# Semaphore credits and a per-pair hand-back in the attention head-pair loop and the expert loop

A Trainium2 kernel in raw Bass, reviewed for correctness before it was run.

## The reference

~~~python
import numpy as np
import jax
import jax.numpy as jnp
def _softmax(x, axis=-1):
    return jax.nn.softmax(x, axis=axis)
def _gelu(x):
    return jax.nn.gelu(x, approximate=True)
def _silu(x):
    return jax.nn.silu(x)
def _sigmoid(x):
    return jax.nn.sigmoid(x)
def _layernorm(x, axis=-1, eps=1e-05):
    m = jnp.mean(x, axis=axis, keepdims=True)
    v = jnp.var(x, axis=axis, keepdims=True)
    return (x - m) / jnp.sqrt(v + eps)
def _scatter_add(tgt, idx, src, axis=0):
    return tgt.at[idx].add(src)
def _segment_sum(src, seg, n):
    return jax.ops.segment_sum(src, seg, n)
kernel_name = 'mk_xattn_ffn_d2_seqx_r8_e0d516'
def setup_inputs(seed: int=0):
    np.random.seed(seed)
    _w = jnp.asarray
    def _rec_inputs():
        import jax
        import jax.numpy as jnp
        _rk = jax.random.key(seed)
        x = 0.000341 + 1 * jax.random.normal(jax.random.fold_in(_rk, 1), (16, 128, 256), jnp.float32)
        _lenS = 128 - jax.random.randint(jax.random.fold_in(_rk, 7), (16,), 0, max(1, 128 // 4) + 1, jnp.int32)
        _lenS2 = 128 - jax.random.randint(jax.random.fold_in(_rk, 8), (16,), 0, max(1, 128 // 4) + 1, jnp.int32)
        _ctx_2048P = jax.random.normal(jax.random.fold_in(_rk, 11), (16, 16, 256), jnp.float32)
        _ctx_2048c = jax.random.dirichlet(jax.random.fold_in(_rk, 511), 0.3 * jnp.ones((16,), jnp.float32), (16, 128))
        _ctx_2048t = jnp.einsum('bsk,bkd->bsd', _ctx_2048c, _ctx_2048P)
        _ctx_2048t = _ctx_2048t * jax.lax.rsqrt(jnp.mean(jnp.square(_ctx_2048t)) + 1e-12) * 0.953939
        ctx_2048 = -1.47943e-05 + 1.00017 * (_ctx_2048t + 0.3 * jax.random.normal(jax.random.fold_in(_rk, 611), (16, 128, 256), jnp.float32))
        return (x, ctx_2048)
    x, ctx_2048 = _rec_inputs()
    def _L0_xattn_setup():
        import jax, jax.numpy as jnp
        import numpy as np
        def _wkv(time_decay, time_first, k, v):
            w = -jnp.exp(time_decay)
            u = time_first
            B, T, C = k.shape
            aa = jnp.zeros((B, C), dtype=k.dtype)
            bb = jnp.zeros((B, C), dtype=k.dtype)
            pp = jnp.full((B, C), -1e+38, dtype=k.dtype)
            def step(carry, kv_t):
                aa, bb, pp = carry
                kt, vt = kv_t
                ww = u + kt
                q = jnp.maximum(pp, ww)
                e1 = jnp.exp(pp - q)
                e2 = jnp.exp(ww - q)
                y_t = (e1 * aa + e2 * vt) / (e1 * bb + e2)
                ww2 = pp + w
                q2 = jnp.maximum(ww2, kt)
                e1b = jnp.exp(ww2 - q2)
                e2b = jnp.exp(kt - q2)
                new_carry = (e1b * aa + e2b * vt, e1b * bb + e2b, q2)
                return (new_carry, y_t)
            ks = jnp.transpose(k, (1, 0, 2))
            vs = jnp.transpose(v, (1, 0, 2))
            _, ys = jax.lax.scan(step, (aa, bb, pp), (ks, vs))
            return jnp.transpose(ys, (1, 0, 2))
        key = jax.random.key(seed)
        k1, k2, k3, k4 = jax.random.split(key, 4)
        B, T, C = (8, 128, 256)
        return {'batch_size': B, 'seq_len': T, 'embedding_dim': C, 'time_decay': jax.random.normal(k1, (C,), dtype=jnp.float32), 'time_first': jax.random.normal(k2, (C,), dtype=jnp.float32), 'k': jax.random.normal(k3, (B, T, C), dtype=jnp.float32), 'v': jax.random.normal(k4, (B, T, C), dtype=jnp.float32)}
    _L0_xattn_all = _L0_xattn_setup()
    _L0_xattn_in = {k: v for k, v in _L0_xattn_all.items() if k in ('time_decay', 'time_first')}
    del _L0_xattn_all
    def _L0_ffn_setup():
        import jax, jax.numpy as jnp
        import numpy as np
        B, T, D = (2, 128, 256)
        H, K, DK = (4, 8, 64)
        E = 2048
        NK = 128
        key = jax.random.key(seed)
        k1, k2, k3, k4, k5 = jax.random.split(key, 5)
        x = jax.random.normal(k1, (B, T, D), dtype=jnp.float32)
        Wq = jax.random.normal(k2, (D, 2 * H * DK), dtype=jnp.float32) * 0.02
        keys = jax.random.normal(k3, (H, NK, 2, DK), dtype=jnp.float32) * 0.02
        e_down = jax.random.normal(k4, (E, D), dtype=jnp.float32) * 0.01
        e_up = jax.random.normal(k5, (E, D), dtype=jnp.float32) * 0.01
        return {'x': x, 'Wq': Wq, 'keys': keys, 'e_down': e_down, 'e_up': e_up}
    _L0_ffn_all = _L0_ffn_setup()
    _L0_ffn_in = {k: v for k, v in _L0_ffn_all.items() if k in ('Wq', 'keys', 'e_down', 'e_up')}
    del _L0_ffn_all
    def _L1_xattn_setup():
        import jax, jax.numpy as jnp
        import numpy as np
        D_MODEL = 256
        NUM_HEADS = 16
        HEAD_DIM = D_MODEL // NUM_HEADS
        def _fq_sym(x, axis):
            s = jnp.max(jnp.abs(x), axis=axis, keepdims=True) / 127.0
            s = jnp.maximum(s, 1e-08)
            q = jnp.clip(jnp.round(x / s), -127.0, 127.0) * s
            return x + jax.lax.stop_gradient(q - x)
        def _fq_unsigned(x, axis):
            s = jnp.max(x, axis=axis, keepdims=True) / 255.0
            s = jnp.maximum(s, 1e-08)
            q = jnp.clip(jnp.round(x / s), 0.0, 255.0) * s
            return x + jax.lax.stop_gradient(q - x)
        key = jax.random.key(seed)
        ks = jax.random.split(key, 8)
        B, N, M, C = (2, 256, 64, D_MODEL)
        return {'x': jax.random.normal(ks[0], (B, N, C), jnp.float32), 'cond': jax.random.normal(ks[1], (B, M, C), jnp.float32), 'Wq': jax.random.normal(ks[2], (C, C), jnp.float32) * 0.02, 'bq': jnp.zeros((C,), jnp.float32), 'Wkv': jax.random.normal(ks[3], (C, 2 * C), jnp.float32) * 0.02, 'bkv': jnp.zeros((2 * C,), jnp.float32), 'Wp': jax.random.normal(ks[4], (C, C), jnp.float32) * 0.02, 'bp': jnp.zeros((C,), jnp.float32)}
    _L1_xattn_all = _L1_xattn_setup()
    _L1_xattn_in = {k: v for k, v in _L1_xattn_all.items() if k in ('Wq', 'bq', 'Wkv', 'bkv', 'Wp', 'bp')}
    del _L1_xattn_all
    def _L1_ffn_setup():
        import jax, jax.numpy as jnp
        import numpy as np
        TOP_K = 4
        key = jax.random.key(seed)
        ks = jax.random.split(key, 8)
        B, S, H = (1, 128, 256)
        E, I = (60, 176)
        I_SH = 704
        s = 0.02
        return {'hidden_states': jax.random.normal(ks[0], (B, S, H), jnp.float32), 'gate_w': jax.random.normal(ks[1], (E, H), jnp.float32) * s, 'shared_gate_w': jax.random.normal(ks[2], (1, H), jnp.float32) * s, 'w13': jax.random.normal(ks[3], (E, 2 * I, H), jnp.float32) * s, 'w2': jax.random.normal(ks[4], (E, H, I), jnp.float32) * s, 'se_gate_up_w': jax.random.normal(ks[5], (2 * I_SH, H), jnp.float32) * s, 'se_down_w': jax.random.normal(ks[6], (H, I_SH), jnp.float32) * s}
    _L1_ffn_all = _L1_ffn_setup()
    _L1_ffn_in = {k: v for k, v in _L1_ffn_all.items() if k in ('gate_w', 'shared_gate_w', 'w13', 'w2', 'se_gate_up_w', 'se_down_w')}
    del _L1_ffn_all
    return {'x': x, 'ctx_2048': ctx_2048, 'L0_xattn_time_decay': _L0_xattn_in['time_decay'], 'L0_xattn_time_first': _L0_xattn_in['time_first'], 'L0_ffn_Wq': _L0_ffn_in['Wq'], 'L0_ffn_keys': _L0_ffn_in['keys'], 'L0_ffn_e_down': _L0_ffn_in['e_down'], 'L0_ffn_e_up': _L0_ffn_in['e_up'], 'L1_xattn_Wq': _L1_xattn_in['Wq'], 'L1_xattn_bq': _L1_xattn_in['bq'], 'L1_xattn_Wkv': _L1_xattn_in['Wkv'], 'L1_xattn_bkv': _L1_xattn_in['bkv'], 'L1_xattn_Wp': _L1_xattn_in['Wp'], 'L1_xattn_bp': _L1_xattn_in['bp'], 'L1_ffn_gate_w': _L1_ffn_in['gate_w'], 'L1_ffn_shared_gate_w': _L1_ffn_in['shared_gate_w'], 'L1_ffn_w13': _L1_ffn_in['w13'], 'L1_ffn_w2': _L1_ffn_in['w2'], 'L1_ffn_se_gate_up_w': _L1_ffn_in['se_gate_up_w'], 'L1_ffn_se_down_w': _L1_ffn_in['se_down_w']}
def reference(x, ctx_2048, L0_xattn_time_decay, L0_xattn_time_first, L0_ffn_Wq, L0_ffn_keys, L0_ffn_e_down, L0_ffn_e_up, L1_xattn_Wq, L1_xattn_bq, L1_xattn_Wkv, L1_xattn_bkv, L1_xattn_Wp, L1_xattn_bp, L1_ffn_gate_w, L1_ffn_shared_gate_w, L1_ffn_w13, L1_ffn_w2, L1_ffn_se_gate_up_w, L1_ffn_se_down_w):
    import jax
    import jax.numpy as jnp
    def _L0_xattn_ref(batch_size, seq_len, embedding_dim, time_decay, time_first, k, v):
        import jax, jax.numpy as jnp
        import numpy as np
        def _wkv(time_decay, time_first, k, v):
            w = -jnp.exp(time_decay)
            u = time_first
            B, T, C = k.shape
            aa = jnp.zeros((B, C), dtype=k.dtype)
            bb = jnp.zeros((B, C), dtype=k.dtype)
            pp = jnp.full((B, C), -1e+38, dtype=k.dtype)
            def step(carry, kv_t):
                aa, bb, pp = carry
                kt, vt = kv_t
                ww = u + kt
                q = jnp.maximum(pp, ww)
                e1 = jnp.exp(pp - q)
                e2 = jnp.exp(ww - q)
                y_t = (e1 * aa + e2 * vt) / (e1 * bb + e2)
                ww2 = pp + w
                q2 = jnp.maximum(ww2, kt)
                e1b = jnp.exp(ww2 - q2)
                e2b = jnp.exp(kt - q2)
                new_carry = (e1b * aa + e2b * vt, e1b * bb + e2b, q2)
                return (new_carry, y_t)
            ks = jnp.transpose(k, (1, 0, 2))
            vs = jnp.transpose(v, (1, 0, 2))
            _, ys = jax.lax.scan(step, (aa, bb, pp), (ks, vs))
            return jnp.transpose(ys, (1, 0, 2))
        assert seq_len <= 128
        return _wkv(time_decay, time_first, k, v)
    def _L0_ffn_ref(x, Wq, keys, e_down, e_up):
        import jax, jax.numpy as jnp
        import numpy as np
        B, T, D = (2, 128, 256)
        H, K, DK = (4, 8, 64)
        E = 2048
        NK = 128
        b, t, d = x.shape
        q = (x @ Wq).reshape(b, t, H, 2, DK)
        q1, q2 = (q[..., 0, :], q[..., 1, :])
        sim1 = jnp.einsum('bthd,hkd->bthk', q1, keys[:, :, 0, :])
        sim2 = jnp.einsum('bthd,hkd->bthk', q2, keys[:, :, 1, :])
        s1, i1 = jax.lax.top_k(sim1, K)
        s2, i2 = jax.lax.top_k(sim2, K)
        all_scores = (s1[..., :, None] + s2[..., None, :]).reshape(b, t, H, K * K)
        all_indices = (i1[..., :, None] * NK + i2[..., None, :]).reshape(b, t, H, K * K)
        final_scores, pk_idx = jax.lax.top_k(all_scores, K)
        final_indices = jnp.take_along_axis(all_indices, pk_idx, axis=-1)
        w_down = e_down[final_indices]
        w_up = e_up[final_indices]
        hidden = jnp.einsum('btd,bthkd->bthk', x, w_down)
        hidden = jax.nn.silu(hidden)
        hidden = hidden * jax.nn.relu(final_scores)
        out = jnp.einsum('bthk,bthkd->btd', hidden, w_up)
        return out
    def _L1_xattn_ref(x, cond, Wq, bq, Wkv, bkv, Wp, bp):
        import jax, jax.numpy as jnp
        import numpy as np
        D_MODEL = 256
        NUM_HEADS = 16
        HEAD_DIM = D_MODEL // NUM_HEADS
        def _fq_sym(x, axis):
            s = jnp.max(jnp.abs(x), axis=axis, keepdims=True) / 127.0
            s = jnp.maximum(s, 1e-08)
            q = jnp.clip(jnp.round(x / s), -127.0, 127.0) * s
            return x + jax.lax.stop_gradient(q - x)
        def _fq_unsigned(x, axis):
            s = jnp.max(x, axis=axis, keepdims=True) / 255.0
            s = jnp.maximum(s, 1e-08)
            q = jnp.clip(jnp.round(x / s), 0.0, 255.0) * s
            return x + jax.lax.stop_gradient(q - x)
        B, N, C = x.shape
        H, hd = (NUM_HEADS, HEAD_DIM)
        q = (x @ Wq + bq).reshape(1, B * N, H, hd)
        kv = (cond @ Wkv + bkv).reshape(1, -1, 2, H, hd)
        k, v = (kv[:, :, 0], kv[:, :, 1])
        scale = 1.0 / np.sqrt(hd).astype(np.float32)
        q = jnp.transpose(q * scale, (0, 2, 1, 3))
        k = jnp.transpose(k, (0, 2, 1, 3))
        v = jnp.transpose(v, (0, 2, 1, 3))
        q = _fq_sym(q, axis=-1)
        k = _fq_sym(k, axis=-1)
        v = _fq_sym(v, axis=2)
        attn = jnp.einsum('bhqd,bhkd->bhqk', q, k)
        attn = jax.nn.softmax(attn.astype(jnp.float32), axis=-1)
        attn = _fq_unsigned(attn, axis=-1)
        out = jnp.einsum('bhqk,bhkd->bhqd', attn, v)
        out = jnp.transpose(out, (0, 2, 1, 3)).reshape(B, N, C)
        return out @ Wp + bp
    def _L1_ffn_ref(hidden_states, gate_w, shared_gate_w, w13, w2, se_gate_up_w, se_down_w):
        import jax, jax.numpy as jnp
        import numpy as np
        TOP_K = 4
        orig_shape = hidden_states.shape
        E, H = gate_w.shape
        I = w2.shape[2]
        x = hidden_states.reshape(-1, H)
        M = x.shape[0]
        gu = x @ se_gate_up_w.T
        I_sh = se_down_w.shape[1]
        shared = jax.nn.silu(gu[:, :I_sh]) * gu[:, I_sh:] @ se_down_w.T
        shared = shared * jax.nn.sigmoid(x @ shared_gate_w.T)
        logits = x @ gate_w.T
        probs = jax.nn.softmax(logits.astype(jnp.float32), axis=-1)
        weights, sel = jax.lax.top_k(probs, TOP_K)
        cw = jnp.zeros((M, E), jnp.float32).at[jnp.arange(M)[:, None], sel].add(weights)
        def step(acc, ews):
            w13_e, w2_e, cw_e = ews
            gu_e = x @ w13_e.T
            h = jax.nn.silu(gu_e[:, :I]) * gu_e[:, I:]
            return (acc + cw_e[:, None] * (h @ w2_e.T), None)
        sparse, _ = jax.lax.scan(step, jnp.zeros((M, H), jnp.float32), (w13, w2, cw.T))
        return (shared + sparse).reshape(orig_shape)
    x = x + _L0_xattn_ref(16, 128, 256, L0_xattn_time_decay, L0_xattn_time_first, _layernorm(x, axis=-1), ctx_2048)
    x = x + _L0_ffn_ref(_layernorm(x, axis=-1), L0_ffn_Wq, L0_ffn_keys, L0_ffn_e_down, L0_ffn_e_up)
    x = x + _L1_xattn_ref(_layernorm(x, axis=-1), ctx_2048, L1_xattn_Wq, L1_xattn_bq, L1_xattn_Wkv, L1_xattn_bkv, L1_xattn_Wp, L1_xattn_bp)
    x = x + _L1_ffn_ref(_layernorm(x, axis=-1), L1_ffn_gate_w, L1_ffn_shared_gate_w, L1_ffn_w13, L1_ffn_w2, L1_ffn_se_gate_up_w, L1_ffn_se_down_w)
    return x
_drawn_inputs = setup_inputs
def setup_inputs(seed=0):
    import zlib
    import numpy as np
    out = dict(_drawn_inputs(seed))
    spreads = {'L1_xattn_bq': (0.0, 2.0), 'L1_xattn_bkv': (0.0, 2.0), 'L1_xattn_bp': (0.0, 0.8)}
    factors = {'L0_ffn_Wq': 8.0,
     'L0_ffn_keys': 8.0,
     'L0_ffn_e_down': 8.0,
     'L0_ffn_e_up': 8.0,
     'L1_xattn_Wq': 8.0,
     'L1_xattn_Wkv': 5.461,
     'L1_ffn_gate_w': 8.0,
     'L1_ffn_shared_gate_w': 21.647,
     'L1_ffn_w13': 8.0,
     'L1_ffn_w2': 8.0,
     'L1_ffn_se_gate_up_w': 5.168,
     'L1_ffn_se_down_w': 5.153}
    for name, (base, spread) in spreads.items():
        noise = np.random.default_rng([zlib.crc32(name.encode()), seed]).standard_normal(out[name].shape)
        drawn = base * np.exp(spread * noise) if base else spread * noise
        out[name] = jnp.asarray(drawn.astype(out[name].dtype))
    for name, factor in factors.items():
        out[name] = (out[name] * factor).astype(out[name].dtype)
    return out
~~~

## The kernel before

This version passed the check below.

Parts that the change does not touch are left out, as marked.

~~~python
import concourse.bass as bass
from concourse import mybir
from contextlib import ExitStack
F32 = mybir.dt.float32
BF16 = mybir.dt.bfloat16
U32 = mybir.dt.uint32
ALU = mybir.AluOpType
ACT = mybir.ActivationFunctionType
AX = mybir.AxisListType
P = 128
BATCH, SEQ, DIM = 16, 128, 256
TILES = BATCH * SEQ // P
TOKENS = TILES * P
CH = DIM // P
EPS = 1e-5
ROUND = 12582912.0
BLK = 512
BLKS = TOKENS // BLK
PK_HEADS, PK_KEYS, PK_TOP, PK_DK = 4, 128, 8, 64
PK_EXPERTS = 2048
PK_ROWS = PK_EXPERTS // P
HEADS, HD = 16, 16
LN255 = 5.541263545158426
MOE, INTER, SH_INTER, MOE_TOP = 60, 176, 704, 4
SHARED = SH_INTER // INTER
EXPERTS = MOE + SHARED
REST = INTER - P
UPCOLS = 2 * P + 64 + REST
# ... lines 29 to 64 left out
def stage_recurrence(nc, ctx, sem, sb, ps, g):
# ... lines 66 to 85 left out
    with nc.Block() as block:
# ... lines 87 to 92 left out
        @block.gpsimd
        def _(pool):
            nc.gpsimd.memset(ident[:, :], 0.0).then_inc(pool_ms, 1)
            pool.wait_ge(pool_ms, 1)
            nc.gpsimd.affine_select(out=ident[:, :], in_=ident[:, :], compare_op=ALU.not_equal, fill=1.0,
                                    base=0, pattern=[[-1, P]], channel_multiplier=1).then_inc(g["ident_ready"], 1)
            pool.wait_ge(par_ready, 1)
            for c in range(CH):
                if c:
                    pool.wait_ge(scans_done, 2 * c)
                nc.gpsimd.memset(decay[:, :], 1.0).then_inc(pool_ms, 1)
                pool.wait_ge(pool_ms, 3 * c + 2)
                nc.gpsimd.tensor_scalar(decay[:, :], decay[:, :], par[:, 5, c:c + 1], None, ALU.mult).then_inc(pool_ms, 1)
                pool.wait_ge(pool_ms, 3 * c + 3)
                nc.gpsimd.memset(decay[:, :].rearrange("p (b t) -> p b t", t=SEQ)[:, :, 0], 0.0).then_inc(pool_ms, 1)
                pool.wait_ge(pool_ms, 3 * c + 4)
                pool.sem_inc(decay_ready, 1)
                pool.wait_ge(ev_ready, c + 1)
                if c:
                    pool.wait_ge(num_done, c)
                nc.gpsimd.tensor_scalar(cur_v[:, :], ev[:, c, :], par[:, 7, c:c + 1], None, ALU.mult)
                nc.gpsimd.tensor_scalar(cur_k[:, :], ek[:, c, :], par[:, 7, c:c + 1], None, ALU.mult).then_inc(cur_ready, 1)
# ... lines 115 to 174 left out
def stage_product_keys(nc, ctx, sem, sb, ps, g):
# ... lines 176 to 178 left out
    PICKS = PK_HEADS * PK_TOP
    TPG = P // PICKS
    GROUPS = TOKENS // TPG
    GPT = P // TPG
    HALF = GPT // 2
# ... lines 184 to 191 left out
    def first(name, shape, dtype=F32):
        return choice.enter_context(nc.sbuf_tensor(name, shape, dtype))
# ... lines 194 to 207 left out
    scratch = nc.dram_tensor("pk_scratch", (3, TOKENS, PICKS), F32, kind="Internal").ap()
    s = {n: sem("b_" + n) for n in (
        "var std normed transposed evacuated chain w_in wide_in mix_ready mix_copied scored scores_used "
        "packed_ready packed_out rows_in rows_tr groups_ready iotas col_ready row_ready spread down_done act_ready hid_ready "
        "hid_used out_done added pool_chain act_used").split()}
    sc = ctx.enter_context(ExitStack())
    psT = sc.enter_context(nc.psum_tensor("b_psT", [P, 2, BLK], F32))
    psS = sc.enter_context(nc.psum_tensor("b_psS", [P, 2, G8 * PK_KEYS], F32))
    with nc.Block() as block:
# ... lines 217 to 222 left out
        @block.gpsimd
        def _(pool):
            for table, pattern in ((iota8, [[1, PK_TOP]]), (iota128, [[1, P]])):
                nc.gpsimd.iota(table[:, :], pattern, base=0, channel_multiplier=0,
                               allow_small_or_imprecise_dtypes=True).then_inc(s["iotas"], 1)
            nc.gpsimd.iota(rowtab[:, :, :], [[1, PK_ROWS], [0, TPG]], base=0, channel_multiplier=0,
                           allow_small_or_imprecise_dtypes=True).then_inc(s["pool_chain"], 1)
            pool.wait_ge(s["pool_chain"], 1)
            nc.gpsimd.affine_select(out=rowtab[:, :, :], in_=rowtab[:, :, :], compare_op=ALU.is_ge, fill=-1.0,
                                    base=0, pattern=[[0, PK_ROWS], [-PICKS, TPG]], channel_multiplier=1).then_inc(s["pool_chain"], 1)
            pool.wait_ge(s["pool_chain"], 2)
            nc.gpsimd.affine_select(out=rowtab[:, :, :], in_=rowtab[:, :, :], compare_op=ALU.is_ge, fill=-1.0,
                                    base=PICKS - 1, pattern=[[0, PK_ROWS], [PICKS, TPG]], channel_multiplier=-1).then_inc(s["iotas"], 1)
# ... lines 236 to 248 left out
        def _(dve):
# ... lines 250 to 253 left out
            for i in range(TILES):
                if i + 2 < TILES:
                    norm_tile(nc, dve, i + 2, resid, xn, mv, work, s["normed"], s["transposed"])
                dve.wait_ge(s["scored"], i + 1)
                part = psS[:, i % 2, :].rearrange("p (g k) -> p g k", g=G8)
                tv = top_v[:, i % 2, :, :]
# ... lines 260 to 303 left out
        def _(pe):
# ... lines 305 to 310 left out
            for i in range(TILES + 1):
# ... lines 312 to 320 left out
                for n in range(2):
                    for c in range(CH):
                        last = nc.tensor.matmul(psS[:, j % 2, n * BLK:(n + 1) * BLK], xnT[:, c, j * P:(j + 1) * P],
                                                mix[:, c, n * BLK:(n + 1) * BLK], start=(c == 0), stop=(c == CH - 1))
                last.then_inc(s["scored"], 1)
    choice.close()
    rows = sb("pk_rows", [P, 3, GROUPS // P, P])
# ... lines 328 to 334 left out
    psR = sc.enter_context(nc.psum_tensor("b_psR", [P, BLK], F32))
    psD = sc.enter_context(nc.psum_tensor("b_psD", [P, 2, BLK], F32))
    psG = sc.enter_context(nc.psum_tensor("b_psG", [P, GPT, PK_ROWS, TPG], F32))
    psO = sc.enter_context(nc.psum_tensor("b_psO", [P, BLK], F32))
    with nc.Block() as block:
# ... lines 340 to 349 left out
        def _(dve):
# ... lines 351 to 368 left out
            for i in range(TILES):
# ... lines 370 to 374 left out
                if i:
                    dve.wait_ge(s["out_done"], i)
                off = i * P % BLK
                for r in range(PK_ROWS):
                    last = nc.vector.tensor_tensor(hid[:, r, :].rearrange("p (g t) -> p g t", t=TPG), psG[:, :, r, :],
                                                   act_d[:, r, off:off + P].rearrange("p (g t) -> p g t", t=TPG), ALU.mult)
                last.then_inc(s["hid_ready"], 1)
                dve.wait_ge(s["out_done"], i + 1)
                nc.vector.tensor_tensor(resid[:, i, :], psO[:, 0:DIM], resid[:, i, :], ALU.add).then_inc(s["added"], 1)
        @block.gpsimd
        def _(pool):
            pool.wait_ge(s["groups_ready"], 3)
            for n in range(2 * TILES):
                if n >= 2:
                    pool.wait_ge(s["spread"], n - 1)
                g0 = n * HALF
                for k in range(HALF):
# ... lines 392 to 403 left out
        def _(pe):
# ... lines 405 to 412 left out
            for i in range(TILES):
# ... lines 414 to 433 left out
                if i:
                    pe.wait_ge(s["added"], i)
                for r in range(PK_ROWS):
                    last = nc.tensor.matmul(psO[:, 0:DIM], hid[:, r, :], up[:, r, :], start=(r == 0), stop=(r == PK_ROWS - 1))
                last.then_inc(s["out_done"], 1)
    sc.close()
def stage_attention(nc, ctx, sem, sb, ps, g):
    resid, ctxT, xnT, ident, xn = g["resid"], g["ctxT"], g["xnT"], g["ident"], g["xn"]
    stats, mv, work = g["stats"], g["mv"], g["work"]
    PAIRS = HEADS // 2
    K3 = 3 * HD
    PADDED = 64
    identb = sb("c_identb", [P, P], BF16)
    qT = sb("c_qT", [P, PAIRS, TOKENS], BF16)
    kT = sb("c_kT", [P, PAIRS, TOKENS], BF16)
    values = sb("c_values", [P, TILES, DIM], BF16)
    heads_out = sb("c_heads_out", [P, TILES, DIM])
    wp = sb("c_wp", [P, CH, DIM])
    bp = sb("c_bp", [P, DIM])
    v_scale = sb("c_v_scale", [P, CH, 3])
    q_scale = sb("c_q_scale", [P, HEADS, TILES])
    scratch = ctx.enter_context(ExitStack())
    def first(name, shape, dtype=F32):
        return scratch.enter_context(nc.sbuf_tensor(name, shape, dtype))
    wq = first("c_wq", [P, CH, DIM])
    wkv = first("c_wkv", [P, CH, 2 * DIM])
    bq = first("c_bq", [P, 2 * DIM])
    bv = first("c_bv", [P, CH])
    vT = first("c_vT", [P, CH, TOKENS])
    v_int = first("c_v_int", [P, CH, TOKENS], BF16)
    qk = first("c_qk", [P, 2, 2, HEADS, HD])
    amax = first("c_amax", [P, 2, 3, 2, HEADS])
    khat = first("c_khat", [P, 3, HEADS, HD])
    qrows = first("c_qrows", [P, 2, HEADS, PADDED], BF16)
    krows = first("c_krows", [P, 2, HEADS, PADDED], BF16)
    s = {n: sem("c_" + n) for n in (
        "var std normed transposed evacuated chain w_in late_in projected v_mm v_copied v_ready v_tr v_back "
        "rows_ready rows_tr rows_back consts pool_chain qk_free q_loaded scale_neg scored s_taken bias_ready exp_done "
        "rounded p_tr p_back pv_done normalised bchain inverted o_tr o_back out_done added wp_ready scale_ready").split()}
    sc = ctx.enter_context(ExitStack())
    psT = sc.enter_context(nc.psum_tensor("c_psT", [P, 2, BLK], F32))
    psQ = sc.enter_context(nc.psum_tensor("c_psQ", [P, 2, BLK], F32))
    psV = sc.enter_context(nc.psum_tensor("c_psV", [P, 2, BLK], F32))
    psR = sc.enter_context(nc.psum_tensor("c_psR", [P, 2, PAIRS, P], BF16))
    with nc.Block() as block:
        @block.sync
        def _(sp):
            sp.dma_start(wkv[:, :, :], g["wkv_d"].rearrange("(c p) n -> p c n", p=P)).then_inc(s["w_in"], 16)
            sp.dma_start(bv[:, :], g["bv_d"]).then_inc(s["w_in"], 16)
            sp.dma_start(wq[:, :, :], g["wq_d"].rearrange("(c p) n -> p c n", p=P)).then_inc(s["w_in"], 16)
            sp.dma_start(bq[:, 0:DIM], g["bq_d"].to_broadcast([P, DIM])).then_inc(s["w_in"], 16)
            sp.dma_start(bq[:, DIM:], g["bkv_d"][:, 0:DIM].to_broadcast([P, DIM])).then_inc(s["w_in"], 16)
            sp.dma_start(bp[:, :], g["bp_d"].to_broadcast([P, DIM])).then_inc(s["late_in"], 16)
            sp.dma_start(wp[:, :, :], g["wp_d"].rearrange("(c p) n -> p c n", p=P)).then_inc(s["late_in"], 16)
        @block.gpsimd
        def _(pool):
            nc.gpsimd.tensor_copy(identb[:, :], ident[:, :])
            nc.gpsimd.memset(qrows[:, :, :, :], 0.0)
            nc.gpsimd.memset(krows[:, :, :, :], 0.0).then_inc(s["consts"], 1)
        def store_rows(i, act):
            for n, dst in ((2 * i, qT), (2 * i + 1, kT)):
                act.wait_ge(s["rows_tr"], n + 1)
                nc.scalar.activation(dst[:, :, i * P:(i + 1) * P], psR[:, n % 2, :, :], ACT.Copy).then_inc(s["rows_back"], 1)
        @block.scalar
        def _(act):
            act.wait_ge(s["w_in"], 80)
            for n in range(CH * BLKS):
                c, b = n // BLKS, n % BLKS
                act.wait_ge(s["v_mm"], n + 1)
                nc.scalar.activation(vT[:, c, b * BLK:(b + 1) * BLK], psV[:, n % 2, :], ACT.Identity,
                                     bias=bv[:, c:c + 1]).then_inc(s["v_copied"], 1)
            norm_std(nc, act, work, s["var"], s["std"])
            for i in range(TILES):
                act.wait_ge(s["transposed"], i + 1)
                nc.scalar.activation(xnT[:, :, i * P:(i + 1) * P],
                                     psT[:, i % 2, 0:DIM].rearrange("p (c t) -> p c t", c=CH),
                                     ACT.Copy).then_inc(s["evacuated"], 1)
# ... lines 511 to 514 left out
        def _(dve):
# ... lines 516 to 534 left out
            for i in range(TILES):
# ... lines 536 to 557 left out
                for part in range(3):
                    kp = krows[:, u, :, part * HD:(part + 1) * HD]
                    copy = nc.vector.tensor_copy(kp, khat[:, part, :, :])
                    if part == 2:
                        copy.then_inc(s["rows_ready"], 1)
                    else:
                        link(copy)
                        link(nc.vector.tensor_tensor(khat[:, part + 1, :, :], khat[:, part, :, :], kp, ALU.subtract))
# ... lines 566 to 593 left out
                    pe.wait_ge(s["rows_ready"], 2 * i - 2)
                for z in range(2):
                    src, w = ((xnT, wq), (ctxT, wkv))[z]
                    for k in range(CH):
                        last = nc.tensor.matmul(psQ[:, i % 2, z * DIM:(z + 1) * DIM], src[:, k, i * P:(i + 1) * P],
                                                w[:, k, 0:DIM], start=(k == 0), stop=(k == CH - 1))
                last.then_inc(s["projected"], 1)
                if i:
                    rows_of(i - 1)
            rows_of(TILES - 1)
            pe.wait_ge(s["v_ready"], CH)
            for i in range(TILES):
                if i >= 2:
                    pe.wait_ge(s["v_back"], i - 1)
                for c in range(CH):
                    last = nc.tensor.transpose(psV[:, i % 2, 0:P].bitcast(BF16)[:, c * P:(c + 1) * P],
                                               v_int[:, c, i * P:(i + 1) * P], identb[:, :])
                last.then_inc(s["v_tr"], 1)
    sc.close()
    scratch.close()
    qh = sb("c_qh", [P, TOKENS], BF16)
    kh = sb("c_kh", [P, TOKENS], BF16)
    sq = sb("c_sq", [P, 2, TILES, 2])
    scores = sb("c_scores", [P, 2, TOKENS])
    exps = sb("c_exps", [P, 2, TOKENS])
    probs = sb("c_probs", [P, 2, TOKENS], BF16)
    probsT = sb("c_probsT", [P, 2, TILES, P], BF16)
    row = sb("c_row", [P, 4, 6])
    UNITS = 2 * TILES
    HALFW = TOKENS // 2
    TR, PV = 2, 3
    sc = ctx.enter_context(ExitStack())
    psS = sc.enter_context(nc.psum_tensor("c_psS", [P, 2, HALFW], F32))
    psP = sc.enter_context(nc.psum_tensor("c_psP", [P, TILES, P], BF16))
    psO = sc.enter_context(nc.psum_tensor("c_psO", [P, 2, BLK], F32))
    with nc.Block() as block:
        @block.tensor
        def _(pe):
            with pe.Fori(0, PAIRS) as p:
                base = p * UNITS
                pe.wait_ge(s["q_loaded"], p + 1)
                for n in range(UNITS + PV):
                    if n < UNITS:
                        u, i = n // TILES, n % TILES
                        r0 = PADDED * u
                        for half in range(2):
                            pe.wait_ge(s["s_taken"], (base + n) * 2 + half - 1 if n or half else base * 2)
                            for b in range(2):
                                k0 = half * HALFW + b * BLK
                                last = nc.tensor.matmul(psS[:, half, b * BLK:(b + 1) * BLK], qh[r0:r0 + K3, i * P:(i + 1) * P],
                                                        kh[r0:r0 + K3, k0:k0 + BLK],
                                                        start=True, stop=True)
                            last.then_inc(s["scored"], 1)
                    m = n - TR
                    if 0 <= m < UNITS:
                        pe.wait_ge(s["rounded"], base + m + 1)
                        pe.wait_ge(s["p_back"], base + m)
                        for c in range(TILES):
                            last = nc.tensor.transpose(psP[:, c, :], probs[:, m % 2, c * P:(c + 1) * P], identb[:, :])
                        last.then_inc(s["p_tr"], 1)
                    m = n - PV
                    if m >= 0:
                        u = m // TILES
                        pe.wait_ge(s["normalised"], base + m - 1 if m else base)
                        pe.wait_ge(s["p_back"], base + m + 1)
                        for c in range(TILES):
                            last = nc.tensor.matmul(psO[:, m % 2, 0:HD], probsT[:, m % 2, c, :],
                                                    values[:, c, bass.ds((p * 2 + u) * HD, HD)],
                                                    start=(c == 0), stop=(c == TILES - 1))
                        last.then_inc(s["pv_done"], 1)
        @block.gpsimd
        def _(pool):
            with pool.Fori(0, PAIRS) as p:
                base = p * UNITS
                pool.wait_ge(s["scored"], base * 2)
                nc.gpsimd.tensor_copy(qh[:, :], qT[:, bass.ds(p, 1), :].rearrange("p a t -> p (a t)"))
                nc.gpsimd.tensor_copy(kh[:, :], kT[:, bass.ds(p, 1), :].rearrange("p a t -> p (a t)")).then_inc(s["q_loaded"], 1)
                pool.wait_ge(s["exp_done"], base)
                nc.gpsimd.tensor_copy(sq[:, 0, :, :], q_scale[:, bass.ds(p * 2, 2), :].rearrange("p h i -> p i h")).then_inc(s["pool_chain"], 1)
                pool.wait_ge(s["pool_chain"], p + 1)
                pool.sem_inc(s["scale_ready"], 1)
        @block.scalar
        def _(act):
            with act.Fori(0, PAIRS) as p:
                base = p * UNITS
                act.wait_ge(s["scale_ready"], p + 1)
                for n in range(UNITS + TR):
                    if n < UNITS:
                        u, i = n // TILES, n % TILES
                        act.wait_ge(s["bias_ready"], base + n + 1)
                        if n >= 2:
                            act.wait_ge(s["rounded"], base + n - 1)
                        nc.scalar.activation(exps[:, n % 2, :], scores[:, n % 2, :], ACT.Exp, bias=row[:, n % 4, 3:4],
                                             scale=sq[:, 0, i, u:u + 1], accum_out=row[:, n % 4, 4:5]).then_inc(s["exp_done"], 1)
                    m = n - TR
                    if m >= 0:
                        act.wait_ge(s["p_tr"], base + m + 1)
                        if m >= 2:
                            act.wait_ge(s["pv_done"], base + m - 1)
                        nc.scalar.activation(probsT[:, m % 2, :, :], psP[:, :, :], ACT.Copy).then_inc(s["p_back"], 1)
        @block.vector
        def _(dve):
            with dve.Fori(0, PAIRS) as p:
                base = p * UNITS
                dve.wait_ge(s["scale_ready"], p + 1)
                nc.vector.tensor_scalar(sq[:, 1, :, :], sq[:, 0, :, :], -1.0, None, ALU.mult).then_inc(s["scale_neg"], 1)
                dve.wait_ge(s["scale_neg"], p + 1)
                for n in range(UNITS + PV):
                    if n < UNITS:
                        u, i = n // TILES, n % TILES
                        r = row[:, n % 4, :]
                        if n >= 2:
                            dve.wait_ge(s["exp_done"], base + n - 1)
                        for half in range(2):
                            dve.wait_ge(s["scored"], (base + n) * 2 + half + 1)
                            nc.vector.tensor_scalar(scores[:, n % 2, half * HALFW:(half + 1) * HALFW], psS[:, half, :], 0.0, -3.0e38,
                                                    ALU.add, ALU.max, accum_out=r[:, half:half + 1]).then_inc(s["s_taken"], 1)
                        dve.wait_ge(s["s_taken"], (base + n) * 2 + 2)
                        nc.vector.tensor_tensor(r[:, 2:3], r[:, 0:1], r[:, 1:2], ALU.max).then_inc(s["bchain"], 1)
                        dve.wait_ge(s["bchain"], base + n + 1)
                        nc.vector.tensor_scalar(r[:, 3:4], r[:, 2:3], sq[:, 1, i, u:u + 1], LN255, ALU.mult, ALU.add).then_inc(s["bias_ready"], 1)
                    m = n - 1
                    if 0 <= m < UNITS:
                        dve.wait_ge(s["exp_done"], base + m + 1)
                        if m >= 2:
                            dve.wait_ge(s["p_tr"], base + m - 1)
                        nc.vector.tensor_scalar(probs[:, m % 2, :], exps[:, m % 2, :], ROUND, ROUND, ALU.add,
                                                ALU.subtract).then_inc(s["rounded"], 1)
                    m = n - PV
                    if m >= 0:
                        h, i, r = p * 2 + m // TILES, m % TILES, row[:, m % 4, :]
                        nc.vector.reciprocal(r[:, 5:6], r[:, 4:5]).then_inc(s["inverted"], 1)
                        dve.wait_ge(s["inverted"], base + m + 1)
                        dve.wait_ge(s["pv_done"], base + m + 1)
                        nc.vector.tensor_scalar(heads_out[:, i, bass.ds(h * HD, HD)], psO[:, m % 2, 0:HD], r[:, 5:6], None,
                                                ALU.mult).then_inc(s["normalised"], 1)
    sc.close()
    sc = ctx.enter_context(ExitStack())
    oT = sb("c_oT", [P, 2, DIM])
    psT2 = sc.enter_context(nc.psum_tensor("c_psT2", [P, 2, BLK], F32))
    psO2 = sc.enter_context(nc.psum_tensor("c_psO2", [P, 2, BLK], F32))
    with nc.Block() as block:
        @block.tensor
        def _(pe):
            for i in range(TILES + 1):
                if i < TILES:
                    if i >= 2:
                        pe.wait_ge(s["o_back"], i - 1)
                    for c in range(CH):
                        last = nc.tensor.transpose(psT2[:, i % 2, c * P:(c + 1) * P], heads_out[:, i, c * P:(c + 1) * P], ident[:, :])
                    last.then_inc(s["o_tr"], 1)
                if i:
                    j = i - 1
                    pe.wait_ge(s["o_back"], j + 1)
                    if j >= 2:
                        pe.wait_ge(s["added"], j - 1)
                    for c in range(CH):
                        last = nc.tensor.matmul(psO2[:, j % 2, 0:DIM], oT[:, j % 2, c * P:(c + 1) * P], wp[:, c, :],
                                                start=(c == 0), stop=(c == CH - 1))
                    last.then_inc(s["out_done"], 1)
        @block.scalar
        def _(act):
            for i in range(TILES):
                act.wait_ge(s["o_tr"], i + 1)
                if i >= 2:
                    act.wait_ge(s["out_done"], i - 1)
                nc.scalar.activation(oT[:, i % 2, :], psT2[:, i % 2, 0:DIM], ACT.Copy).then_inc(s["o_back"], 1)
        @block.vector
        def _(dve):
            dve.wait_ge(s["late_in"], 32)
            for i in range(TILES):
                nc.vector.tensor_tensor(resid[:, i, :], resid[:, i, :], bp[:, :], ALU.add).then_inc(s["bchain"], 1)
            dve.wait_ge(s["bchain"], PAIRS * UNITS + TILES)
            for i in range(TILES):
                dve.wait_ge(s["out_done"], i + 1)
                nc.vector.tensor_tensor(resid[:, i, :], psO2[:, i % 2, 0:DIM], resid[:, i, :], ALU.add).then_inc(s["added"], 1)
    sc.close()
def stage_experts(nc, ctx, sem, sb, ps, g):
    resid, xnT, ident, xn = g["resid"], g["xnT"], g["ident"], g["xn"]
    stats, mv, work = g["stats"], g["mv"], g["work"]
    LOG = MOE + 1
# ... lines 775 to 788 left out
    s = {n: sem("d_" + n) for n in (
        "var std normed transposed evacuated chain g_in iota logged lready exp_done routed "
        "w0_in w1_in up_done h0_done silu h_ready down_done added sig used0 used1").split()}
    sc = ctx.enter_context(ExitStack())
    psT = sc.enter_context(nc.psum_tensor("d_psT", [P, 2, BLK], F32))
    psL = sc.enter_context(nc.psum_tensor("d_psL", [P, 2, BLK], F32))
    with nc.Block() as block:
# ... lines 796 to 798 left out
        @block.gpsimd
        def _(pool):
            nc.gpsimd.iota(iota[:, :], [[1, MOE]], base=0, channel_multiplier=0,
                           allow_small_or_imprecise_dtypes=True).then_inc(s["iota"], 1)
        @block.scalar
        def _(act):
            norm_std(nc, act, work, s["var"], s["std"])
            for i in range(TILES + 1):
# ... lines 807 to 811 left out
                if i:
                    j, u = i - 1, (i - 1) % 2
                    act.wait_ge(s["lready"], j + 1)
                    nc.scalar.activation(pr[:, u, 0:MOE], logits[:, u, 0:MOE], ACT.Exp, bias=small[:, u, 0:1],
                                         accum_out=small[:, u, 1:2])
                    nc.scalar.activation(pr[:, u, MOE:LOG], logits[:, u, MOE:LOG], ACT.Exp, scale=-1.0).then_inc(s["exp_done"], 1)
        @block.vector
        def _(dve):
# ... lines 820 to 824 left out
            for i in range(TILES):
# ... lines 826 to 830 left out
                nc.vector.tensor_reduce(small[:, u, 0:1], logits[:, u, 0:MOE], AX.X, ALU.max, negate=True).then_inc(s["lready"], 1)
                dve.wait_ge(s["exp_done"], i + 1)
                link(nc.vector.reciprocal(small[:, u, 2:3], small[:, u, 1:2]))
                link(nc.vector.tensor_scalar(pr[:, u, 0:MOE], pr[:, u, 0:MOE], small[:, u, 2:3], None, ALU.mult))
                link(nc.vector.max(top[:, u, :], pr[:, u, 0:MOE]))
                link(nc.vector.max_index(top_i[:, u, :], top[:, u, :], pr[:, u, 0:MOE]))
                link(nc.vector.tensor_copy(top_f[:, u, :], top_i[:, u, :]))
                w = route[:, i, 0:MOE]
                link(nc.vector.tensor_scalar(w, iota[:, :], top_f[:, u, 0:1], top[:, u, 0:1], ALU.is_equal, ALU.mult))
                for k in range(1, MOE_TOP):
                    link(nc.vector.tensor_scalar(term[:, u, :], iota[:, :], top_f[:, u, k:k + 1], top[:, u, k:k + 1],
                                                 ALU.is_equal, ALU.mult))
                    link(nc.vector.tensor_tensor(w, w, term[:, u, :], ALU.add))
                link(nc.vector.tensor_scalar(small[:, u, 3:4], pr[:, u, MOE:LOG], 1.0, None, ALU.add))
                link(nc.vector.reciprocal(small[:, u, 4:5], small[:, u, 3:4]))
                link(nc.vector.tensor_copy(route[:, i, MOE:EXPERTS], small[:, u, 4:5].to_broadcast([P, SHARED])))
        @block.tensor
        def _(pe):
            pe.wait_ge(s["g_in"], 16)
            for i in range(TILES + 1):
                if i < TILES:
                    transpose_tile(nc, pe, i, xn, psT, ident, s["normed"], s["transposed"], s["evacuated"])
                if i:
                    j = i - 1
                    pe.wait_ge(s["evacuated"], j + 1)
                    if j >= 2:
                        pe.wait_ge(s["lready"], j - 1)
                    for c in range(CH):
                        last = nc.tensor.matmul(psL[:, j % 2, 0:LOG], xnT[:, c, j * P:(j + 1) * P], gates[:, c, :],
                                                start=(c == 0), stop=(c == CH - 1))
                    last.then_inc(s["logged"], 1)
    sc.close()
    sc = ctx.enter_context(ExitStack())
    psU = sc.enter_context(nc.psum_tensor("d_psU", [P, 2, 3, BLK], F32))
    psD = sc.enter_context(nc.psum_tensor("d_psD", [P, 2, BLK], F32))
    STEPS = 2 * BLKS
    loads = (s["w0_in"], s["w1_in"])
    with nc.Block() as block:
        @block.sync
        def _(sp):
            with sp.Fori(0, EXPERTS // 2) as e:
                for x in range(2):
                    sp.wait_ge((s["used0"], s["used1"])[x], e)
                    sp.dma_start(w_up[:, x, :, :], g["up13_d"][bass.ds(e * 2 + x, 1), :, :].rearrange("e (c p) n -> p (e c) n", p=P)).then_inc(loads[x], 16)
                    sp.dma_start(w_down[:, x, 0, :], g["w2_d"][bass.ds(e * 2 + x, 1), 0:P, :].rearrange("e i d -> i (e d)")).then_inc(loads[x], 16)
                    sp.dma_start(w_down[0:REST, x, 1, :], g["w2_d"][bass.ds(e * 2 + x, 1), P:INTER, :].rearrange("e i d -> i (e d)")).then_inc(loads[x], 16)
        @block.tensor
        def _(pe):
            with pe.Fori(0, EXPERTS // 2) as e:
                base = e * STEPS
                for n in range(STEPS + 1):
                    if n < STEPS:
                        x, b = n // BLKS, n % BLKS
                        if b == 0:
                            pe.wait_ge(loads[x], (e + 1) * 48)
                        if n >= 2:
                            pe.wait_ge(s["h_ready"], base + n - 1)
                        cols = xnT[:, :, b * BLK:(b + 1) * BLK]
                        for k in range(3):
                            width = P if k < 2 else UPCOLS - 2 * P
                            for c in range(CH):
                                last = nc.tensor.matmul(psU[0:width, n % 2, k, :], w_up[:, x, c, k * P:k * P + width], cols[:, c, :],
                                                        start=(c == 0), stop=(c == CH - 1))
                        last.then_inc(s["up_done"], 1)
                    if n:
                        m = n - 1
                        x, b = m // BLKS, m % BLKS
                        pe.wait_ge(s["h_ready"], base + m + 1)
                        for half in range(2):
                            pe.wait_ge(s["added"], (base + m) * 2 + half - 1 if m or half else base * 2)
                            for j in range(2):
                                t0 = (2 * half + j) * P
                                out = psD[:, half, j * DIM:(j + 1) * DIM]
                                nc.tensor.matmul(out, hidden[:, m % 2, 0, t0:t0 + P], w_down[:, x, 0, :], start=True, stop=False)
                                last = nc.tensor.matmul(out, hidden[0:REST, m % 2, 1, t0:t0 + P], w_down[0:REST, x, 1, :], start=False, stop=True)
                            last.then_inc(s["down_done"], 1)
                        if b == BLKS - 1:
                            pe.wait_ge(s["down_done"], (base + m) * 2 + 2)
                            pe.sem_inc((s["used0"], s["used1"])[x], 1)
        @block.scalar
        def _(act):
            with act.Fori(0, EXPERTS // 2) as e:
                base = e * STEPS
                for n in range(STEPS):
                    act.wait_ge(s["up_done"], base + n + 1)
                    if n >= 2:
                        act.wait_ge(s["h_ready"], base + n - 1)
                    nc.scalar.activation(gate[:, n % 2, 0, :], psU[:, n % 2, 0, :], ACT.Silu)
                    nc.scalar.activation(gate[0:REST, n % 2, 1, :], psU[0:REST, n % 2, 2, :], ACT.Silu).then_inc(s["silu"], 1)
        @block.vector
        def _(dve):
            with dve.Fori(0, EXPERTS // 2) as e:
                base = e * STEPS
                for n in range(STEPS + 1):
                    if n < STEPS:
                        dve.wait_ge(s["silu"], base + n + 1)
                        if n >= 2:
                            dve.wait_ge(s["down_done"], (base + n - 1) * 2)
                        nc.vector.tensor_tensor(hidden[:, n % 2, 0, :], gate[:, n % 2, 0, :], psU[:, n % 2, 1, :], ALU.mult)
                        nc.vector.tensor_tensor(hidden[0:REST, n % 2, 1, :], gate[0:REST, n % 2, 1, :], psU[64:64 + REST, n % 2, 2, :],
                                                ALU.mult).then_inc(s["h_ready"], 1)
                    if n:
                        m = n - 1
                        x, b = m // BLKS, m % BLKS
                        for half in range(2):
                            dve.wait_ge(s["down_done"], (base + m) * 2 + half + 1)
                            for j in range(2):
                                i = b * BLK // P + 2 * half + j
                                last = nc.vector.scalar_tensor_tensor(resid[:, i, :], psD[:, half, j * DIM:(j + 1) * DIM],
                                                                      route[:, i, bass.ds(e * 2 + x, 1)], resid[:, i, :],
                                                                      ALU.mult, ALU.add)
                            last.then_inc(s["added"], 1)
    sc.close()
def stage_store(nc, ctx, sem, sb, ps, g):
# ... lines 945 to 950 left out
def build(nc, arrays, out, stages=4):
    with ExitStack() as ctx:
        def sem(name):
            return ctx.enter_context(nc.semaphore(name))
        def sb(name, shape, dtype=F32):
            return ctx.enter_context(nc.sbuf_tensor(name, shape, dtype))
        def ps(name, shape, dtype=F32):
            return ctx.enter_context(nc.psum_tensor(name, shape, dtype))
# ... lines 959 to 970 left out
        for n, stage in enumerate((stage_recurrence, stage_product_keys, stage_attention, stage_experts)[:stages]):
            with ExitStack() as own:
                def own_sb(name, shape, dtype=F32):
                    return own.enter_context(nc.sbuf_tensor(name, shape, dtype))
                def own_ps(name, shape, dtype=F32):
                    return own.enter_context(nc.psum_tensor(name, shape, dtype))
# ... lines 977 to 1008 left out
def kernel(**inputs):
# ... lines 1010 to 1014 left out
    aps = {n: nc.dram_tensor("in_" + n, a.shape, mybir.dt.from_np(a.dtype), kind="ExternalInput").ap() for n, a in arrays.items()}
    out = nc.dram_tensor("out", (BATCH, SEQ, DIM), F32, kind="ExternalOutput").ap()
# ... lines 1017 to 1020 left out
~~~

## The change

The change reworks the loop semaphores so that no wait inside a runtime loop asks for zero on the first trip. Each of six semaphores that guard a reusable buffer (`s_taken`, `p_back`, `normalised`, `used0`, `used1`, and the experts' `added`) gets one credit before its loop, and every wait on it rises by one. The GPSIMD loader of the attention loop no longer waits on `scored` and `exp_done`. It waits on a new semaphore, `pair_free`, which the Vector engine raises once at the end of each head pair.

~~~diff
--- before.py
+++ after.py
@@ -468,9 +468,9 @@
     krows = first("c_krows", [P, 2, HEADS, PADDED], BF16)
     s = {n: sem("c_" + n) for n in (
         "var std normed transposed evacuated chain w_in late_in projected v_mm v_copied v_ready v_tr v_back "
         "rows_ready rows_tr rows_back consts pool_chain qk_free q_loaded scale_neg scored s_taken bias_ready exp_done "
-        "rounded p_tr p_back pv_done normalised bchain inverted o_tr o_back out_done added wp_ready scale_ready").split()}
+        "rounded p_tr p_back pv_done normalised bchain inverted o_tr o_back out_done added scale_ready pair_free").split()}
     sc = ctx.enter_context(ExitStack())
     psT = sc.enter_context(nc.psum_tensor("c_psT", [P, 2, BLK], F32))
     psQ = sc.enter_context(nc.psum_tensor("c_psQ", [P, 2, BLK], F32))
     psV = sc.enter_context(nc.psum_tensor("c_psV", [P, 2, BLK], F32))
@@ -628,17 +628,19 @@
     psO = sc.enter_context(nc.psum_tensor("c_psO", [P, 2, BLK], F32))
     with nc.Block() as block:
         @block.tensor
         def _(pe):
+            for credited in ("s_taken", "p_back", "normalised"):
+                pe.sem_inc(s[credited], 1)
             with pe.Fori(0, PAIRS) as p:
                 base = p * UNITS
                 pe.wait_ge(s["q_loaded"], p + 1)
                 for n in range(UNITS + PV):
                     if n < UNITS:
                         u, i = n // TILES, n % TILES
                         r0 = PADDED * u
                         for half in range(2):
-                            pe.wait_ge(s["s_taken"], (base + n) * 2 + half - 1 if n or half else base * 2)
+                            pe.wait_ge(s["s_taken"], (base + n) * 2 + half if n or half else base * 2 + 1)
                             for b in range(2):
                                 k0 = half * HALFW + b * BLK
                                 last = nc.tensor.matmul(psS[:, half, b * BLK:(b + 1) * BLK], qh[r0:r0 + K3, i * P:(i + 1) * P],
                                                         kh[r0:r0 + K3, k0:k0 + BLK],
@@ -646,30 +648,29 @@
                             last.then_inc(s["scored"], 1)
                     m = n - TR
                     if 0 <= m < UNITS:
                         pe.wait_ge(s["rounded"], base + m + 1)
-                        pe.wait_ge(s["p_back"], base + m)
+                        pe.wait_ge(s["p_back"], base + m + 1)
                         for c in range(TILES):
                             last = nc.tensor.transpose(psP[:, c, :], probs[:, m % 2, c * P:(c + 1) * P], identb[:, :])
                         last.then_inc(s["p_tr"], 1)
                     m = n - PV
                     if m >= 0:
                         u = m // TILES
-                        pe.wait_ge(s["normalised"], base + m - 1 if m else base)
-                        pe.wait_ge(s["p_back"], base + m + 1)
+                        pe.wait_ge(s["normalised"], base + m if m else base + 1)
+                        pe.wait_ge(s["p_back"], base + m + 2)
                         for c in range(TILES):
                             last = nc.tensor.matmul(psO[:, m % 2, 0:HD], probsT[:, m % 2, c, :],
                                                     values[:, c, bass.ds((p * 2 + u) * HD, HD)],
                                                     start=(c == 0), stop=(c == TILES - 1))
                         last.then_inc(s["pv_done"], 1)
         @block.gpsimd
         def _(pool):
+            pool.sem_inc(s["pair_free"], 1)
             with pool.Fori(0, PAIRS) as p:
-                base = p * UNITS
-                pool.wait_ge(s["scored"], base * 2)
+                pool.wait_ge(s["pair_free"], p + 1)
                 nc.gpsimd.tensor_copy(qh[:, :], qT[:, bass.ds(p, 1), :].rearrange("p a t -> p (a t)"))
                 nc.gpsimd.tensor_copy(kh[:, :], kT[:, bass.ds(p, 1), :].rearrange("p a t -> p (a t)")).then_inc(s["q_loaded"], 1)
-                pool.wait_ge(s["exp_done"], base)
                 nc.gpsimd.tensor_copy(sq[:, 0, :, :], q_scale[:, bass.ds(p * 2, 2), :].rearrange("p h i -> p i h")).then_inc(s["pool_chain"], 1)
                 pool.wait_ge(s["pool_chain"], p + 1)
                 pool.sem_inc(s["scale_ready"], 1)
         @block.scalar
@@ -707,9 +708,9 @@
                         for half in range(2):
                             dve.wait_ge(s["scored"], (base + n) * 2 + half + 1)
                             nc.vector.tensor_scalar(scores[:, n % 2, half * HALFW:(half + 1) * HALFW], psS[:, half, :], 0.0, -3.0e38,
                                                     ALU.add, ALU.max, accum_out=r[:, half:half + 1]).then_inc(s["s_taken"], 1)
-                        dve.wait_ge(s["s_taken"], (base + n) * 2 + 2)
+                        dve.wait_ge(s["s_taken"], (base + n) * 2 + 3)
                         nc.vector.tensor_tensor(r[:, 2:3], r[:, 0:1], r[:, 1:2], ALU.max).then_inc(s["bchain"], 1)
                         dve.wait_ge(s["bchain"], base + n + 1)
                         nc.vector.tensor_scalar(r[:, 3:4], r[:, 2:3], sq[:, 1, i, u:u + 1], LN255, ALU.mult, ALU.add).then_inc(s["bias_ready"], 1)
                     m = n - 1
@@ -726,8 +727,9 @@
                         dve.wait_ge(s["inverted"], base + m + 1)
                         dve.wait_ge(s["pv_done"], base + m + 1)
                         nc.vector.tensor_scalar(heads_out[:, i, bass.ds(h * HD, HD)], psO[:, m % 2, 0:HD], r[:, 5:6], None,
                                                 ALU.mult).then_inc(s["normalised"], 1)
+                dve.sem_inc(s["pair_free"], 1)
     sc.close()
     sc = ctx.enter_context(ExitStack())
     oT = sb("c_oT", [P, 2, DIM])
     psT2 = sc.enter_context(nc.psum_tensor("c_psT2", [P, 2, BLK], F32))
@@ -867,16 +869,19 @@
     loads = (s["w0_in"], s["w1_in"])
     with nc.Block() as block:
         @block.sync
         def _(sp):
+            sp.sem_inc(s["used0"], 1)
+            sp.sem_inc(s["used1"], 1)
             with sp.Fori(0, EXPERTS // 2) as e:
                 for x in range(2):
-                    sp.wait_ge((s["used0"], s["used1"])[x], e)
+                    sp.wait_ge((s["used0"], s["used1"])[x], e + 1)
                     sp.dma_start(w_up[:, x, :, :], g["up13_d"][bass.ds(e * 2 + x, 1), :, :].rearrange("e (c p) n -> p (e c) n", p=P)).then_inc(loads[x], 16)
                     sp.dma_start(w_down[:, x, 0, :], g["w2_d"][bass.ds(e * 2 + x, 1), 0:P, :].rearrange("e i d -> i (e d)")).then_inc(loads[x], 16)
                     sp.dma_start(w_down[0:REST, x, 1, :], g["w2_d"][bass.ds(e * 2 + x, 1), P:INTER, :].rearrange("e i d -> i (e d)")).then_inc(loads[x], 16)
         @block.tensor
         def _(pe):
+            pe.sem_inc(s["added"], 1)
             with pe.Fori(0, EXPERTS // 2) as e:
                 base = e * STEPS
                 for n in range(STEPS + 1):
                     if n < STEPS:
@@ -896,9 +901,9 @@
                         m = n - 1
                         x, b = m // BLKS, m % BLKS
                         pe.wait_ge(s["h_ready"], base + m + 1)
                         for half in range(2):
-                            pe.wait_ge(s["added"], (base + m) * 2 + half - 1 if m or half else base * 2)
+                            pe.wait_ge(s["added"], (base + m) * 2 + half if m or half else base * 2 + 1)
                             for j in range(2):
                                 t0 = (2 * half + j) * P
                                 out = psD[:, half, j * DIM:(j + 1) * DIM]
                                 nc.tensor.matmul(out, hidden[:, m % 2, 0, t0:t0 + P], w_down[:, x, 0, :], start=True, stop=False)
~~~

## The check

The check is the build for the chip, then a run in the instruction-level simulator with its race detector on. The run must end, and the outputs must be finite and agree with the reference within bounds. The ways it can end:

A. it passes
B. a data race: two accesses to the same memory (SBUF, PSUM or DRAM) that nothing orders, a PSUM bank conflict among them
C. a semaphore race: a wait that different increments can meet, or an increment or clear that is not ordered with a wait and can change what the wait sees
D. deadlock or hang: instructions wait on each other for ever, whether the build finds the cycle, the simulator stops, or the run times out
E. NaN or inf turns up in an output or on the way
F. wrong values: finite, but they differ from the reference by more than the check allows
G. a read of memory that was never written or still holds another tile's data, or an access out of bounds
H. the build refuses the kernel: no space, an operand or instruction that the hardware rules do not allow, or a check of the builder such as low-precision accumulation
I. the chip stops the program with an error

## The review, before the run

**1. Pool reload of `qh`, `kh` and `sq[:, 0]` (the only real change of ordering).** Pool now waits only on `pool.wait_ge(s["pair_free"], p + 1)`. DVE raises it by a plain `dve.sem_inc`, which need not wait for DVE instructions still in flight. So it covers only what DVE itself has waited for.
- `qh` and `kh` are read by PE score matmuls. DVE waits on `scored` up to `(base + 31) * 2 + 2`, the last half of the pair, so all those reads are finished.
- `sq[:, 0]` is read by ACT as `scale=`. DVE waits `exp_done >= base + m + 1` for every m up to 31, so all 32 exponentials are finished.
- `sq[:, 0]` is also read by DVE for the negation. DVE waits `scale_neg >= p + 1` before going on.
- The tail of DVE work that may still be in flight writes `heads_out` and reads `psO` and `row`. Pool touches none of these.

Counts: the pool credit makes 1 and trip 0 waits for 1. DVE's increment for trip p-1 makes p+1, which is what trip p waits for. The `sem_inc` sits inside `Fori` and outside the `n` loop, so it fires once per trip.

Deadlock: finishing pair p-1 needs nothing from pool's trip p. PE then blocks on `q_loaded`, ACT and DVE on `scale_ready`, and pool releases all three. Prefetch is lost, which costs only time.

**2. `s_taken`.** With the credit, n=0 waits for `base*2 + 1` on both halves, so all earlier takes are done.
- n=1 half 0 waits for `base*2 + 2`: the credit plus the take of n=0 half 0.
- n=1 half 1 waits for `base*2 + 3`. Each bank pair in `psS` is therefore free before it is rewritten.
- DVE's own wait moved from +2 to `(base + n) * 2 + 3`. At n=0 that is the credit plus both halves, so the maximum still sees both `accum_out` values. A missed update here would have been a stale read; it was not missed.

**3. `p_back`.** The transpose waits for `base + m + 1` (m copies plus the credit), so `psP` is drained. PV waits for `base + m + 2`, so copy m has landed in `probsT`. ACT does not wait on this semaphore.

**4. `normalised`.** m=0 and m=1 wait for `base + 1`, so the previous pair is all drained. m=2 waits for `base + 2`, so m=0 is drained. Two `psO` slots match.

**5. Experts.** `added` has the same form as `s_taken`: `base*2 + 1` for m=0, and `(base + m) * 2 + half` after. No other wait on it appears in the shown stage. `used0`/`used1`: SP credits both and trip e waits for `e + 1`, meaning e releases by PE. The release is still behind `pe.wait_ge(s["down_done"], (base + m) * 2 + 2)`. The `loads` counts of 48 per trip are untouched.

**6. Semaphores now raised by two engines.** This deserves the least trust, since a wait that either engine's increment could meet would be a semaphore race.
- In each case the crediting engine waits for its own credit before it issues the work that leads to the other engine's first increment. PE waits `s_taken >= 1` before the first score matmul, `p_back >= 1` before the first transpose, `normalised >= 1` before the first PV, and `added >= 1` before the first down matmul.
- SP waits `used >= 1` before the first load, and pool waits `pair_free >= 1` before the first copy.
- So the credit is always the first increment, and the order of increments is fixed.

**7. Build.** `wp_ready` leaves the list and `pair_free` enters, so the semaphore count is the same. No shown line uses `wp_ready`; a use in the omitted lines would be a KeyError, and `late_in` already serves that purpose. `sem_inc` was in use on PE and Pool; it is new on SP and DVE. `base` was dropped from the pool body together with all its uses.

**8. Numerics, shapes, PSUM groups.** No operand, shape or accumulation flag changes.

Chances: A 88%, B 3%, C 4%, D 1%, E 0.5%, F 1%, G 0.5%, H 1.5%, I 0.5%.

Forecast: A.

## The result

The version passed the check.

## Which parts matter

Each of these was run through the same check:

- the change without its part at lines 650 to 658 (from `pe.wait_ge(s["p_back"], base + m)`) of the kernel before: read memory that it had not written, or went out of bounds ("RuntimeError: Attempt to read data for sbuf tensor c_probsT (id: 74) accessed memory that's uninitialized")
- the change without its part at lines 666 to 711 (from `with pool.Fori(0, PAIRS) as p:`) of the kernel before: failed with a data race ("RaceCondition: Single-core race (core 0) / READ(c_row) without proper synchronization with prior op WRITE(c_row) which is DVE instruction #1243, but this READ is only synchronized with DVE instructions through #1242. / Prior Instruction I-6893 : DVE TensorScalarPtr wait:S[c_scored]>=R[DVE_tmp_6890] out=[dt.float32@c_scores_set+1024:[[4096, 128], [1, 1024]], dt.float32@c_row_set+1:[[24, 128], [1, 1]]] in=[dt.float32@c_psS_set+1024:[[2048, 128], [1, 1024]], 0, -300000000000000000000000000000000000000] op0=AluOpType.add reverse0=False op1=AluOpType.max reve")
- the change without its part at lines 730 to 873 (from `sc.close()`) of the kernel before: deadlocked ("DeadlockException: Deadlock detected! / simulate(): machine quiescent with 6 timeline(s) still parked — deadlock: /   core 0 I-6876: parked on SemWait { wait: SyncWait { sync_type: semaphore, id: 188, ant_name: Some("c_scale_ready"), wait_mode: sem_ge_reg, wait_value: None, wait_reg: Some("DVE_tmp_6873") }, receive_overhead_ns: 7 }")

## Why

**`p_back`.** PE adds one credit before the loop, so trip 0 starts at 1 and each ACT copy into `probsT` adds one.
- The transpose of unit m waits for `base + m + 1`, which is the credit plus the base + m earlier copies. `psP` has therefore been read out before it is rewritten.
- The PV matmul waits for `base + m + 2`, so copy m itself has landed.

The run without the part at lines 650 to 658 kept the credit but left these waits unraised. With base 0 and m = 0, the old PV wait asks for 1, which the credit alone meets. PE then reads `probsT` before ACT has written it, and the run stopped on `c_probsT` as uninitialized. That part also holds the `normalised` wait, whose own effect the run does not separate.

**`s_taken` on DVE.** `dve.wait_ge(s["s_taken"], (base + n) * 2 + 3)` counts the credit, all earlier takes and both halves of unit n. Left at `+ 2`, the credit, the earlier takes and half 0 meet it, and the maximum reads `r[:, 1:2]` before half 1's `accum_out` is ordered.

The run without lines 666 to 711 shows this. The unordered write goes to `c_row_set+1`, with scores and `psS` both at `+1024`, which is half 1. The printed message does not show the reading instruction; by the code only DVE's maximum reads that element, so both instructions are on DVE. The Trainium skill, "VectorE: DVE Perf Modes", says the drain between Vector instructions does not make such a read safe. That run also put back the old pool waits, but the reported race does not involve them.

**`pair_free`.** Pool's credit gives 1 for trip 0, and DVE adds one after each pair. In pool's body, `pool.wait_ge(s["pair_free"], p + 1)` comes first and `pool.sem_inc(s["scale_ready"], 1)` last. In DVE's body, `dve.wait_ge(s["scale_ready"], p + 1)` comes first and `dve.sem_inc(s["pair_free"], 1)` last.

Without lines 730 to 873, DVE's increment is gone. Trip 0 still passes on the credit. On trip 1 pool needs 2 and the semaphore stays at 1, so pool never raises `scale_ready` to 2 and DVE waits for that. The printed timeline is parked on `c_scale_ready` with a DVE register, as the count predicts. The other parked timelines are not printed.

**What `pair_free` covers.** DVE raises it after waiting for the last `scored` of the pair (so `qh` and `kh` are no longer read), for every `exp_done` (so ACT's reads of `sq[:, 0]` are over) and for `scale_neg` (its own read). Raising it earlier in the DVE body, before those waits, would let pool overwrite operands in use (not run).

**Two engines on one semaphore.** Each crediting engine waits for its own credit before issuing the work that leads to the other engine's first increment. PE, for example, waits for `s_taken` at 1 before the first score matmul. The credit is thus always the first increment.

**Experts.** `added` follows the form of `s_taken`. SP waits for `e + 1` on `used0` and `used1`, which is its credit plus e releases by PE. The third run left out the SP credits together with their raised waits, so that half stayed consistent, and it deadlocked earlier in attention.

**Not settled.** No run isolates the experts' counts, `normalised`, PE's `s_taken` waits or the coverage of `pair_free`. For these there is the passing run and the arithmetic. The old version passed as well, so nothing shown says that the zero waits were a fault.

## On a chip

The Trainium skill, "PSUM — Partial Sum Buffer", says a sequencer-only semaphore instruction waits for earlier instructions to be dispatched, not completed. On a chip, then, `dve.sem_inc(s["pair_free"], 1)` may fire while DVE's last writes to `heads_out` are in flight; by the code pool touches none of that data, so the hand-back rests on DVE's earlier waits. No chip run is shown.

## The review in hindsight

The forecast was right, and its reasons agree with the runs. The deciding step was counting every wait on a credited semaphore, including the consumer's own: "DVE's own wait moved from +2 to `(base + n) * 2 + 3`". It added that "A missed update here would have been a stale read", and the run with that wait left at `+ 2` raced on `c_row`, half 1. Its reading of the PV wait, "so copy m has landed in `probsT`", names the property that broke when the `p_back` waits stayed unraised.

On `pair_free` it treated the increment as covering "only what DVE itself has waited for" and listed those waits one by one. That is the right way to judge a bare `sem_inc`. Its trip count, a credit of 1 and p+1 after trip p-1, is the count that fails when DVE's increment is left out.

It named the semaphores raised by two engines as the place of least trust and closed that by showing the credit always comes first. The full version passed, and no omission run tested that ordering directly. No real flaw stands out.

## What to carry to other kernels

When a semaphore gets a starting credit, raise every wait on it by the same amount, including waits by the engine that does the incrementing. A missed wait is met one event early: in these runs waits left unraised gave an uninitialised read in one place and a data race in another. When several release conditions are replaced by one hand-back, check that it fires on every trip, and list what the signalling engine has waited for, because a sequencer increment does not vouch for that engine's own work still in flight.
